# A change to a kernel

A Trainium2 kernel in raw Bass. Each change is traced through the code before it is run; then its result is given, and at the end why.

## The inputs

From the reference program:

~~~python
kernel_name = 'mk_gnn_ffn_d4_gnn_r8_fc1d30'
~~~

The reference program's inputs, by name, type and shape:

~~~text
x: float32 [512, 512]
src: int32 [8704]
dst: int32 [8704]
edge_attr_2: float32 [8704, 2]
edge_weight: float32 [8704]
L0_gnn_Wq: float32 [512, 512]
L0_gnn_bq: float32 [512]
L0_gnn_Wk: float32 [512, 512]
L0_gnn_bk: float32 [512]
L0_gnn_Wv: float32 [512, 512]
L0_gnn_bv: float32 [512]
L0_gnn_Wo: float32 [512, 512]
L0_gnn_bo: float32 [512]
L0_ffn_ln1_g: float32 [512]
L0_ffn_ln1_b: float32 [512]
L0_ffn_Wq: float32 [512, 512]
L0_ffn_bq: float32 [512]
L0_ffn_Wk: float32 [512, 512]
L0_ffn_bk: float32 [512]
L0_ffn_Wv: float32 [512, 512]
L0_ffn_bv: float32 [512]
L0_ffn_Wo: float32 [512, 512]
L0_ffn_bo: float32 [512]
L0_ffn_gate_W: float32 [512, 8]
L0_ffn_gate_b: float32 [8]
L0_ffn_W1: float32 [8, 512, 2048]
L0_ffn_b1: float32 [8, 2048]
L0_ffn_W2: float32 [8, 2048, 512]
L0_ffn_b2: float32 [8, 512]
L1_gnn_Wl: float32 [3, 512, 512]
L1_gnn_bl: float32 [3, 512]
L1_gnn_Wr: float32 [3, 512, 512]
L1_gnn_br: float32 [3, 512]
L1_gnn_We: float32 [3, 2, 512]
L1_gnn_att: float32 [3, 512]
L1_gnn_b_out: float32 [3, 512]
L1_gnn_gamma: float32 [3, 512]
L1_gnn_beta: float32 [3, 512]
L1_ffn_ln_g: float32 [512]
L1_ffn_ln_b: float32 [512]
L1_ffn_attn_w: float32 [512, 512]
L1_ffn_attn_b: float32 [512]
L1_ffn_gate_w: float32 [8, 512]
L1_ffn_fc1_w: float32 [8, 2048, 512]
L1_ffn_fc1_b: float32 [8, 2048]
L1_ffn_fc2_w: float32 [8, 512, 2048]
L1_ffn_fc2_b: float32 [8, 512]
L1_ffn_next_w: float32 [512, 512]
L1_ffn_next_b: float32 [512]
L2_gnn_weight: float32 [512, 512]
L2_gnn_bias: float32 [512]
L2_ffn_gate_w: float32 [512, 16]
L2_ffn_w1: float32 [16, 512, 256]
L2_ffn_b1: float32 [16, 256]
L2_ffn_w2: float32 [16, 256, 512]
L2_ffn_b2: float32 [16, 512]
L2_ffn_sw1: float32 [512, 256]
L2_ffn_sb1: float32 [256]
L2_ffn_sw2: float32 [256, 512]
L2_ffn_sb2: float32 [512]
L3_gnn_gate_W: float32 [512, 4]
L3_gnn_gate_b: float32 [4]
L3_gnn_Wl: float32 [4, 2, 512, 512]
L3_gnn_bl: float32 [4, 2, 512]
L3_gnn_Wr: float32 [4, 2, 512, 512]
L3_ffn_router_w: float32 [8, 512]
L3_ffn_w_gate: float32 [8, 512, 1024]
L3_ffn_w_up: float32 [8, 512, 1024]
L3_ffn_w_down: float32 [8, 1024, 512]
~~~

## The kernel

This version passes the check below. Parts that the changes do not touch are left out, as marked.

~~~python
from contextlib import ExitStack
import concourse.bass as bass
import numpy as np
from concourse import mybir
F32 = mybir.dt.float32
F16 = mybir.dt.float16
BF16 = mybir.dt.bfloat16
I32 = mybir.dt.int32
U32 = mybir.dt.uint32
ALU = mybir.AluOpType
ACT = mybir.ActivationFunctionType
AX = mybir.AxisListType
P = 128
N = 512
D = 512
T = N // P
EDGES = 8704
ET = EDGES // P
EB = ET + T
EA = EB + T
# ... lines 21 to 27 left out
DEEP = 8
FAR_AHEAD = 16
QUAD = 4
LAG = QUAD + 1
WORD = 8
EW = -(-EA // WORD)
EX_SCALE = 16384.0
class Ticker:
    def __init__(self, sem):
        self.sem, self.base = sem, 0
# ... lines 38 to 45 stand in the diff
    def link(self, ins):
        self.n += 1
        ins.then_inc(self.t.sem, 1)
        self.eng.wait_ge(self.t.sem, self.t.at(self.n) + self.loop)
    def close(self, total=None):
        self.t.base += self.n if total is None else total
def later(step, first):
    return not isinstance(step, int) or step >= first
def rows_of(w):
    return w.rearrange("(k p) n -> p k n", p=P)
def bcast(v, n=P):
    return v.rearrange("(a d) -> a d", a=1).to_broadcast([n, v.shape[0]])
# ... lines 58 to 63 stand in the diff
def constants(k, edges):
    with k.nc.Block() as block:
        @block.gpsimd
        def _(gp):
            ch = Chain(gp, k.pool_step)
            gp.iota(k.ramp_i, pattern=[[1, N]], base=0, channel_multiplier=0)
            gp.iota(k.node_i[:], pattern=[[P, T]], base=0, channel_multiplier=1).then_inc(k.ready.sem, 1)
# ... lines 71 to 80 left out
        def _(sp):
            for to, frm in ((k.raw_src[:], k.i["src"].rearrange("(p j) -> p j", p=P)),
                            (k.raw_dst[:], k.i["dst"].rearrange("(p j) -> p j", p=P)),
                            (k.drawn_ea[:], k.i["edge_attr_2"].rearrange("(p j) c -> p j c", p=P)),
                            (k.drawn_ew[:], k.i["edge_weight"].rearrange("(p j) -> p j", p=P))):
                sp.dma_start(to, frm).then_inc(k.loaded.sem, 16)
            sp.dma_start(k.X[:], rows_of(k.i["x"])).then_inc(k.slot[0].sem, 16)
# ... lines 88 to 99 left out
class EdgeSort:
    def __init__(self, k, c, c_sort):
        self.k = k
        self.slot = sb(c_sort, k, "slots", [P, ET], I32, "right")
        self.pay = sb(c_sort, k, "payload", [P, ET, WORDS], side="right")
        self.tot = sb(c_sort, k, "tot", [P, T], side="right")
        self.back = sb(c, k, "back", [P, EB, WORDS])
        self.sent = 0
# ... lines 108 to 114 left out
        self.slot_f, self.own = sb(c, k, "slot_f", [P, ET]), sb(c, k, "own", [P, EW * WORD])
        self.word = sb(c, k, "word", [P, EW])
    def vector(self, v):
        k, dst, ge, m, rank = self.k, self.dst, self.ge, self.m, self.rank
        off, n_b, tiles, end, slot_f, own = self.off, self.n_b, self.tiles, self.end, self.slot_f, self.own
        ch = Chain(v, k.dve_step)
# ... lines 121 to 200 left out
def split3(v, ch, parts, value, rest):
    ch.link(v.tensor_copy(parts[0], value))
    ch.link(v.tensor_tensor(rest, value, parts[0], ALU.subtract))
    ch.link(v.tensor_copy(parts[1], rest))
    ch.link(v.tensor_tensor(rest, rest, parts[1], ALU.subtract))
    return v.tensor_copy(parts[2], rest)
def clear_banks(pe, k, banks):
# ... lines 208 to 217 stand in the diff
        parts = sb(c, k, "parts", [P, ET, 7], BF16)
        rest = sb(c, k, "rest", [P, ET, 2])
# ... lines 220 to 224 left out
        with nc.Block() as block:
            @block.sync
            def _(sp):
                sp.dma_start(k.edges_d.rearrange("(p j) c -> p (j c)", p=P), edges.back[:].rearrange("p j c -> p (j c)")
                             ).then_inc(k.stored[0].sem, 16)
                sp.wait_ge(k.slot[0].sem, k.slot[0].at(16))
                sp.wait_ge(k.stored[0].sem, k.stored[0].at(16))
            @block.vector
            def _(v):
# ... lines 234 to 240 left out
                def step(i, u):
                    if later(i, 2):
                        v.wait_ge(k.mm.sem, k.mm.at(i - 1))
                    v.tensor_scalar(oh_s[u][:], k.ramp[:], k.drawn_src[:, bass.ds(i, 1)], None, ALU.is_equal)
                    v.tensor_scalar(oh_d[u][:], k.ramp[:], k.drawn_dst[:, bass.ds(i, 1)], None,
                                    ALU.is_equal).then_inc(k.ready.sem, 1)
# ... lines 247 to 252 left out
            def _(pe):
                def step(i, u, first=False, last=False):
# ... lines 255 to 271 left out
        with nc.Block() as block:
            @block.scalar
            def _(a):
                for t in range(T):
                    a.activation(k.C[:, t, :], k.ps[:, t, :], ACT.Copy).then_inc(k.copied.sem, 1)
            @block.vector
            def _(v):
# ... lines 279 to 293 left out
                last.then_inc(k.ready.sem, 1)
                v.wait_ge(k.mm.sem, k.mm.at(1))
                v.wait_ge(k.copied.sem, k.copied.at(T))
# ... lines 297 to 299 left out
                ch.link(v.tensor_reduce(k.has_out[:], k.C[:], AX.X, ALU.max))
                ch.link(v.tensor_scalar(k.has_out[:], k.has_out[:], 0.0, None, ALU.is_gt))
                ch.close()
            @block.tensor
            def _(pe):
                pe.wait_ge(k.ready.sem, k.ready.at(1))
                for t in range(T):
                    m = pe.matmul(k.ps[:, T, t * P:(t + 1) * P], k.ones[:], diag[:, t, :], start=True, stop=True)
                m.then_inc(k.mm.sem, 1)
        done((k.mm, 1), (k.ready, 1), (k.copied, T))
def layernorm(k, x, rows, cols, gain=None, relu=False, early=None, gain_loaded=None):
    nc = k.nc
    with ExitStack() as c:
        stats = sb(c, k, "stats", [P, T, 6])
        mv = sb(c, k, "mv", [P, T, 2])
        rstd = sb(c, k, "rstd", [P, T])
        with nc.Block() as block:
            if early is not None:
                @block.sync
                def _(sp):
                    early(sp)
            @block.vector
            def _(v):
# ... lines 323 to 328 left out
                last.then_inc(k.ready.sem, 1)
                v.wait_ge(k.copied.sem, k.copied.at(1))
# ... lines 331 to 344 left out
                for t in range(T):
                    steps[-1](t).then_inc(k.tp.sem, 1)
# ... lines 347 to 349 left out
                ch.close()
            @block.scalar
            def _(a):
                a.wait_ge(k.ready.sem, k.ready.at(1))
                a.activation(rstd[:], mv[:, :, 1], ACT.Sqrt, bias=k.eps[:, 0:1]).then_inc(k.copied.sem, 1)
                for f in (0, 2):
                    a.wait_ge(k.mm.sem, k.mm.at(f + 1))
                    a.activation(cols[:, f, :], k.ps[:, f, :], ACT.Copy)
            @block.tensor
            def _(pe):
                for t in range(T):
                    pe.wait_ge(k.tp.sem, k.tp.at(t + 1))
                    for f in range(T):
                        m = pe.transpose(k.ps[:, f, t * P:(t + 1) * P], rows[:, t, f * P:(f + 1) * P], k.ident[:])
                        if t == T - 1:
                            m.then_inc(k.mm.sem, 1)
        done((k.ready, 1), (k.copied, 1), (k.mm, T), (k.tp, T))
def mm_rows(pe, k, bank, cols, w, start=True, stop=True):
    for t in range(T):
        for f in range(T):
            m = pe.matmul(k.ps[:, bank + t, :], cols[:, f, t * P:(t + 1) * P], w[:, f, :],
                          start=start and f == 0, stop=stop and f == T - 1)
    return m
def mm_cols(pe, k, bank, w, cols, start=True, stop=True):
# ... lines 374 to 378 left out
def attention(k, w, mask, base, out, more=None):
# ... lines 380 to 382 left out
    with ExitStack() as c:
        W = [sb(c, k, f"w{j}", [P, T, D]) for j in range(4)]
# ... lines 385 to 390 left out
        def weights(sp):
            for dst, src in ((bq[:], w["bq"]), (bk[:], w["bk"]), (bv[:], bcast(w["bv"])), (bo[:], bcast(w["bo"]))):
                sp.dma_start(dst, src).then_inc(k.loaded.sem, 16)
            for j, m in enumerate((w["Wq"], w["Wk"], w["Wv"], w["Wo"])):
                sp.dma_start(W[j][:], rows_of(m)).then_inc(k.slot[j].sem, 16)
            if more is not None:
                more(sp)
        layernorm(k, k.X, k.N, k.NT, early=weights)
        with nc.Block() as block:
            @block.tensor
            def _(pe):
# ... lines 402 to 439 left out
                def weigh(n):
# ... lines 441 to 483 left out
            def _(v):
# ... lines 485 to 516 left out
                for t in range(T):
                    last = v.tensor_tensor(out[:, t, :], base[:, t, :], bo[:], ALU.add)
# ... lines 519 to 558 left out
class Routing:
    def __init__(self, k, c, cols, gate, bias, width, how, choices):
        self.k, self.cols, self.gate, self.bias, self.width, self.how = k, cols, gate, bias, width, how
# ... lines 562 to 568 left out
        self.at = sb(c, k, "at", [P, T, 8], U32)
# ... lines 570 to 576 left out
    def tensor(self, pe, bank=0):
# ... lines 578 to 584 left out
    def vector(self, v, bank=0):
        k, width, how, choices = self.k, self.width, self.how, self.choices
        lg, mx, sm, top, at, atf, masks, wt = (self.lg, self.mx, self.sm, self.top, self.at, self.atf, self.masks,
                                               self.wt)
        ch = Chain(v, k.dve_step)
# ... lines 590 to 613 left out
        for q in range(choices):
            last = v.tensor_tensor(masks[:, :, q, :], k.ramp_f[:, 0:8].unsqueeze(1).to_broadcast([P, T, 8]),
# ... lines 616 to 619 left out
        else:
            v.tensor_tensor(sm[:], top[:, :, 1], top[:, :, 0], ALU.subtract).then_inc(k.gate_ready.sem, 1)
# ... lines 622 to 633 left out
    def done(self):
        k = self.k
        done((k.gate_loaded, 32 if self.bias is not None else 16), (k.gate_mm, 1), (k.gate_ready, 1), (k.gate_exped, 1))
class RoutedFfn:
    def __init__(self, k, c, r, rows, granules, w, hidden, gated, spread, result, beside=None, spare=None):
        self.k, self.r, self.rows, self.granules, self.w, self.gated, self.beside = k, r, rows, granules, w, gated, beside
        self.spread, self.result = spread[0:granules * P, :], result[0:granules * P, :]
        self.HT, self.half, self.ins = hidden // P, hidden // 2, 2 if gated else 1
        self.quads = self.HT // T
        ins, HT, G, choices = self.ins, self.HT, granules, r.choices
        self.W1 = [[sb(c, k, "w1", [P, T, hidden]) for _ in range(ins)] for _ in range(2)]
        self.W2 = [sb(c, k, "w2", [P, HT, D]) for _ in range(2)]
        self.b1 = None if gated else [sb(c, k, "b1", [P, HT]) for _ in range(2)]
        self.b2 = None if gated else [sb(c, k, "b2", [P, D]) for _ in range(2)]
        self.tok = [sb(c, k, "tok", [P, D]) for _ in range(2)]
# ... lines 649 to 659 left out
        self.own, self.own_i = sb(c, k, "own", [P, G + 1]), sb(c, k, "own_i", [P, G + 1], I32)
# ... lines 661 to 664 left out
    def early(self, sp):
# ... lines 666 to 676 left out
        for at, ticker in ((0, k.ffn_first[u]), (half, k.ffn_second[u])):
# ... lines 678 to 703 left out
    def sync(self, sp):
        k = self.k
        n_first, n_second, n_third = self.counts()
        def step(g):
# ... lines 708 to 730 left out
    def tensor(self, pe):
# ... lines 732 to 750 left out
        def step(g):
# ... lines 752 to 788 left out
    def scalar(self, a):
# ... lines 790 to 792 left out
        def step(g):
# ... lines 794 to 811 left out
    def places(self, v):
        k, r, G, choices = self.k, self.r, self.granules, self.r.choices
        ch = Chain(v, k.dve_step)
# ... lines 815 to 819 left out
        n_e, before = k.ps[:, 2, 0:EXPERTS], k.ones[:, 0:EXPERTS]
# ... lines 821 to 827 left out
        for q in range(choices):
            last = v.tensor_tensor(self.pick[:, :, q, :], r.masks[:, :, q, :], self.pos[:], ALU.mult)
# ... lines 830 to 839 left out
    def vector(self, v):
# ... lines 841 to 843 left out
        def step(g):
            u = g % 2
            v.wait_ge(k.ffn_turned.sem, k.ffn_turned.at(g + 1))
            if g:
                v.wait_ge(k.ffn_mm.sem, k.ffn_mm.at(quads * g))
            v.tensor_copy(self.tokT[:].rearrange("p k n -> p (k n)"), k.ps[:, 0, :]).then_inc(k.ffn_cols.sem, 1)
# ... lines 850 to 882 left out
        ch = Chain(v, k.dve_step)
        for q in range(self.r.choices):
            for t in range(T):
                v.wait_ge(k.ffn_back[q][t].sem, k.ffn_back[q][t].at(16))
                last = v.scalar_tensor_tensor(k.X[:, t, :], self.back[q][:, t, :], self.r.wt[:, t, q:q + 1],
# ... lines 888 to 911 left out
    def run(self):
# ... lines 913 to 915 left out
            def _(sp):
                self.sync(sp)
            @block.gpsimd
            def _(gp):
                self.pool(gp)
            @block.tensor
            def _(pe):
                self.tensor(pe)
            @block.scalar
            def _(a):
                self.scalar(a)
            @block.vector
            def _(v):
                self.vector(v)
        self.r.done()
        halves = ((G + 1) // 2, G // 2)
        done(*[(t[u], n * halves[u]) for t, n in zip((k.ffn_first, k.ffn_second, k.ffn_third, k.ffn_tok, k.ffn_stored),
# ... lines 933 to 935 left out
             (k.ffn_sent, 16 * T * choices), (k.ffn_turned, G), (k.ffn_cols, G), (k.ffn_mm, quads * G),
             (k.ffn_hidden, quads * G), (k.ffn_out, G), (k.ffn_y, G), (k.ffn_act, quads * G if self.gated else 0))
class Gat:
    LAYERS = 3
    QUADS = EA // QUAD
    GROUP = 4 * P
    JOBS = 3 + QUADS
    def __init__(self, k, c, c_edges, edges, ahead):
# ... lines 944 to 950 stand in the diff
        (self.dst_out, self.dst_turned, self.dst_rows, self.ea_parts, self.job, self.job_v, self.job_a, self.squared
         ) = sems("dst_out", "dst_turned", "dst_rows", "ea_parts", "job", "job_v", "job_a", "squared")
        (self.stats, self.root, self.normed, self.turned, self.cols, self.xl_done, self.xr_done, self.rows_ready,
         self.rows_stored, self.xr_parts) = sems(
             "stats", "root", "normed", "gat_turned", "gat_cols", "xl_done", "xr_done", "rows_ready", "rows_stored",
             "xr_parts")
        (self.product, self.relued, self.summed, self.dotted, self.linear, self.logit, self.low, self.pens
         ) = sems("product", "relued", "summed", "dotted", "linear", "logit", "low", "pens")
        (self.low_turned, self.low_parts, self.looked_up, self.shifted, self.exped, self.halves, self.chosen,
         self.high, self.added) = sems("low_turned", "low_parts", "looked_up", "shifted", "gat_exped", "halves",
                                       "chosen", "high", "added")
        (self.tile_out, self.tile_turned, self.tile_cols, self.aggregated
         ) = sems("tile_out", "tile_turned", "tile_cols", "aggregated")
        self.oht, self.pen = [sb(c, k, n, [P, EA * P], BF16) for n in ("oht", "pen")]
        self.eaT = sb(c, k, "eaT", [P, self.QUADS * P], BF16)
        self.we = sb(c, k, "we", [P, 3, D], BF16)
        self.pick = sb(c, k, "pick", [P, EA, T])
        self.dst_far = sb(c, k, "dst_far", [P, EA])
        self.XL = sb(c, k, "XL", [P, T, D + 1])
        self.W = [sb(c, k, "w", [P, T, D]) for _ in range(2)]
# ... lines 971 to 976 left out
        self.eac, self.L, self.sdot, self.me = [sb(c, k, n, [P, EA]) for n in ("eac", "L", "sdot", "me")]
# ... lines 978 to 980 left out
        self.mv, self.st = sb(c, k, "mv", [P, T, 2]), sb(c, k, "st", [P, T, 6])
        self.rstd, self.den = sb(c, k, "rstd", [P, T]), sb(c, k, "den", [P, T])
# ... lines 983 to 985 left out
        weights = [room[:, 0:3072]] * 2 + [self.oht[:, 0:6144].bitcast(F32)]
        self.os, self.dh, self.dl = [[[w[:, b + u * n // 2:b + (u + 1) * n // 2].bitcast(F16) for u in range(DEEP)]
                                      for w in weights] for b, n in ((0, N), (DEEP * N // 2, P), (DEEP * (N + P) // 2, P))]
# ... lines 989 to 1001 left out
    def at(self, words, i, width):
        x, s = words[i // WORD], 2 * (i % WORD) - {P: 0, D: 2}[width]
        return (x >> s if s > 0 else x << -s if s < 0 else x) & (width * (T - 1))
    def words(self, eng):
# ... lines 1006 to 1141 left out
    def edge_products(self, pe, l):
        k = self.k
        words = self.words(pe)
# ... lines 1145 to 1147 left out
        for two in range(0, EA, 2):
# ... lines 1149 to 1159 left out
            for i in (two, two + 1):
                bank = k.ps[:, (i + T) % DEEP, :]
# ... lines 1162 to 1186 left out
        words = self.words(pe)
# ... lines 1188 to 1202 left out
        def weigh(t):
            pe.wait_ge(self.tile_cols.sem, self.tile_cols.at(T * l + t + 1))
            for s in range(T):
                m = pe.matmul(k.ps[:, T + t, :], self.A[l][t][:, s * P:(s + 1) * P], self.XL[:, s, 0:D],
                              start=(s == 0), stop=(s == T - 1))
            m.then_inc(self.aggregated.sem, 1)
# ... lines 1209 to 1268 left out
    def empty_jobs(self, a):
        k = self.k
        for n in range(self.JOBS):
# ... lines 1272 to 1278 left out
            else:
# ... lines 1280 to 1283 left out
                a.activation(self.oht[:, q * self.GROUP:(q + 1) * self.GROUP], sq, ACT.Relu, scale=-1.0,
                             bias=k.ones[:, 0:1]).then_inc(self.job_a.sem, 1)
    def vector(self, v):
        k = self.k
        self.ch = ch = Chain(v, k.dve_step)
# ... lines 1289 to 1311 left out
        k, ch = self.k, self.ch
# ... lines 1313 to 1330 left out
        k, ch = self.k, self.ch
# ... lines 1332 to 1354 left out
        k, ch = self.k, self.ch
# ... lines 1356 to 1365 left out
    def edge_logits(self, v, l):
        k, H = self.k, EA // 2
        words = self.words(v)
# ... lines 1369 to 1378 left out
        def linear(i):
# ... lines 1380 to 1387 left out
        def lowest(i):
# ... lines 1389 to 1394 left out
            low = self.M[:, bass.ds(at, P)]
# ... lines 1396 to 1418 left out
    def edge_weights(self, v, l):
        k, ch, h = self.k, self.ch, EA // 2
# ... lines 1421 to 1428 left out
        for half in range(2):
            v.wait_ge(self.looked_up.sem, self.looked_up.at(2 * l + half + 1))
            last = v.tensor_tensor(self.prod[:, half * h:(half + 1) * h], k.ps[:, 1 + half, 0:h * 12].rearrange(
# ... lines 1432 to 1451 left out
        k, ch = self.k, self.ch
# ... lines 1453 to 1467 left out
    def finish(self, v, l, t):
        k, ch = self.k, self.ch
        self.normalise(v, l + 1, t, k.N)
        if l == self.LAYERS - 1:
            if t == 0:
                v.wait_ge(self.gain_rows.sem, self.gain_rows.at(32 * (l + 1)))
            v.wait_ge(self.normed.sem, self.normed.at(T * (l + 1) + t + 1))
# ... lines 1475 to 1477 left out
def gat(k, edges, ahead):
    with ExitStack() as c:
        g = Gat(k, c, c, edges, ahead)
        with k.nc.Block() as block:
            @block.sync
            def _(sp):
                g.sync(sp)
            @block.gpsimd
            def _(gp):
                g.pool(gp)
            @block.tensor
            def _(pe):
                g.tensor(pe)
            @block.scalar
            def _(a):
                g.scalar(a)
            @block.vector
            def _(v):
                g.vector(v)
        done((k.pool_step, 1), (k.counted, 2), (k.ranked, 1), (k.scattered, 16 * ET), (k.sorted, 16),
             *[(k.pool_slot[u], 48 * ((EA - u + FAR_AHEAD - 1) // FAR_AHEAD)) for u in range(FAR_AHEAD)])
def load(k, pairs):
    with k.nc.Block() as block:
        @block.sync
        def _(sp):
            for dst, src in pairs:
                sp.dma_start(dst, src).then_inc(k.loaded.sem, 16)
            sp.wait_ge(k.loaded.sem, k.loaded.at(16 * len(pairs)))
    done((k.loaded, 16 * len(pairs)))
class Positional:
    FF = 2048
    HT = FF // P
    def __init__(self, k, c):
        self.k, self.c = k, c
        room = sb(c, k, "w1", [P, 2 * T * self.FF], side="right")
        self.room = room[:]
        self.W1 = [room[:, u * T * self.FF:(u + 1) * T * self.FF].rearrange("p (f n) -> p f n", f=T) for u in range(2)]
# ... lines 1515 to 1518 left out
    def load_first(self, sp, j, q=None):
# ... lines 1520 to 1525 left out
    def load_second(self, sp, j, q=None):
# ... lines 1527 to 1532 left out
def positional_ffn(k, c, x):
# ... lines 1534 to 1541 left out
    with ExitStack() as c:
        XA = sb(c, k, "xa", [P, T, N])
# ... lines 1544 to 1548 left out
        with ExitStack() as c2:
            gb = [sb(c2, k, "gb", [P, D]) for _ in range(2)]
            N2, N2T = XA, sb(c2, k, "n2t", [P, T, D])
            W = sb(c2, k, "w", [P, T, D])
# ... lines 1553 to 1567 left out
                def _(pe):
                    pe.wait_ge(k.loaded.sem, k.loaded.at(64))
                    mm_cols(pe, k, 0, W, N2T).then_inc(k.mm.sem, 1)
                @block.vector
                def _(v):
                    v.wait_ge(k.mm.sem, k.mm.at(1))
                    for t in range(T):
                        for m in range(2):
                            v.scalar_tensor_tensor(by_expert(XA[:, t, :], m), by_token(k.ps[:, t, :], m),
                                                   ab[:, t:t + 1], by_token(k.NT[:, t, :], m), ALU.add, ALU.add)
            done((k.mm, 1), (k.loaded, 64))
        with ExitStack() as c2:
# ... lines 1580 to 1583 left out
            with nc.Block() as block:
# ... lines 1585 to 1641 left out
                def _(a):
                    for n in range(T * PAIRS):
# ... lines 1644 to 1647 left out
                        for s in range(T):
                            for u in range(2):
                                m = a.activation(hT[:, T * q + s, u * SL:(u + 1) * SL],
                                                 k.ps[:, 4 + q % 2, s * P + u * SL:s * P + (u + 1) * SL], ACT.Gelu,
                                                 bias=b1[:, 2 * (n // T) + u, T * q + s:T * q + s + 1])
# ... lines 1653 to 1678 left out
        W, o = XA, sb(c, k, "o", [P, T, D])
        with nc.Block() as block:
            @block.tensor
            def _(pe):
                pe.wait_ge(k.loaded.sem, k.loaded.at(16))
                mm_rows(pe, k, 0, YT, W).then_inc(k.mm.sem, 1)
            @block.vector
            def _(v):
                v.wait_ge(k.mm.sem, k.mm.at(1))
                for t in range(T):
                    v.tensor_tensor(o[:, t, :], k.ps[:, t, :], nb[:], ALU.add).then_inc(k.ready.sem, 1)
                for t in range(T):
                    v.wait_ge(k.copied.sem, k.copied.at(t + 1))
                    v.tensor_tensor(k.X[:, t, :], k.X[:, t, :], o[:, t, :], ALU.add)
            @block.scalar
            def _(a):
                for t in range(T):
                    a.wait_ge(k.ready.sem, k.ready.at(t + 1))
                    a.activation(o[:, t, :], o[:, t, :], ACT.Gelu).then_inc(k.copied.sem, 1)
# ... lines 1698 to 1788 stand in the diff
    GROUPS = E // GE
    AHEAD = 3
    def __init__(self, k, c):
# ... lines 1792 to 1806 left out
    def early(self, sp):
# ... lines 1808 to 1827 left out
        val, at, at_f = sb(c, k, "val", [E, CAP]), sb(c, k, "at", [E, CAP], U32), sb(c, k, "at_f", [E, CAP])
# ... lines 1829 to 1836 left out
        layernorm(k, k.X, k.N, k.NT, early=lambda sp: x.group(sp, 2))
        with nc.Block() as block:
            @block.sync
            def _(sp):
                sp.dma_start(rows_of(k.rows_d), k.N[:]).then_inc(k.stored[0].sem, 16)
                sp.wait_ge(k.mm.sem, k.mm.at(1))
                sp.wait_ge(k.out.sem, k.out.at(1))
                x.group(sp, 3)
# ... lines 1845 to 2014 left out
def sage(k):
    nc, i_ = k.nc, k.i
    E = 4
    with ExitStack() as c:
# ... lines 2019 to 2023 left out
        W = [[sb(c, k, "w", [P, T, D]) for _ in range(4)] for _ in range(2)]
        b0 = [sb(c, k, "b0", [P, T]) for _ in range(2)]
        b1 = [sb(c, k, "b1", [P, D]) for _ in range(2)]
        def weights(sp, e, u):
# ... lines 2028 to 2039 left out
        layernorm(k, k.X, k.N, k.NT, early=loads)
        with nc.Block() as block:
            @block.tensor
            def _(pe):
                r.tensor(pe, 4)
                mm_cols(pe, k, 0, k.N, k.Cn).then_inc(k.mm.sem, 1)
            @block.scalar
            def _(a):
                r.scalar(a)
                a.wait_ge(k.mm.sem, k.mm.at(1))
                for t in range(T):
                    a.activation(A0[:, t, :], k.ps[:, t, :], ACT.Copy)
# ... lines 2052 to 2062 left out
        with nc.Block() as block:
# ... lines 2064 to 2070 left out
            def _(sp):
                for e in range(2, E):
                    sp.wait_ge(k.heads.sem, k.heads.at(e - 1))
                    weights(sp, e, e % 2)
            @block.tensor
            def _(pe):
                def step(e, u, j):
# ... lines 2078 to 2101 left out
            def _(a):
                def step(e, u, j):
                    for t in range(T):
                        a.wait_ge(k.mm.sem, k.mm.at(t + 1) + e * T)
                        m = a.activation(H1[:, t, :], k.ps[:, t, :], ACT.Relu, bias=b0[u][:, t:t + 1])
                    m.then_inc(k.copied.sem, 1)
                walk(a, step)
            @block.vector
            def _(v):
                ch = Chain(v, k.dve_step)
                def step(e, u, j):
                    ch.n, ch.loop = 2 * T * u, j * (4 * T)
                    for t in range(T):
                        v.wait_ge(k.tp.sem, k.tp.at(t + 1) + e * T)
                        m = v.tensor_copy(PR[:, t, :], k.ps[:, T + t, :])
                    m.then_inc(k.ready.sem, 1)
                    for t in range(T):
# ... lines 2119 to 2122 left out
                        m = v.tensor_tensor(k.X[:, t, :], k.X[:, t, :], o[:, t, :], ALU.add)
                    m.then_inc(k.heads.sem, 1)
                    v.wait_ge(k.heads.sem, k.heads.at(1) + e)
                walk(v, step)
                ch.close(2 * T * E)
        done((k.heads, E), (k.slot[0], 48 * E), (k.slot[1], 48 * E), (k.mm, T * E), (k.copied, E), (k.ready, E),
# ... lines 2129 to 2142 stand in the diff
        k.pos_first, k.pos_second = [[[Ticker(c.enter_context(nc.semaphore(f"{n}{u}{q}"))) for q in range(T)]
                                      for u in range(2)] for n in ("position_first", "position_second")]
        k.gate_loaded, k.gate_mm, k.gate_ready, k.gate_exped = [Ticker(c.enter_context(nc.semaphore(n))) for n in (
            "gate_loaded", "gate_mm", "gate_ready", "gate_exped")]
        k.gain_loaded = Ticker(c.enter_context(nc.semaphore("gain_loaded")))
        k.hidden_turned, k.ec_shared, k.ec_bias = [Ticker(c.enter_context(nc.semaphore(n))) for n in (
            "hidden_turned", "choice_shared", "choice_bias")]
        k.ec_first, k.ec_second = [[Ticker(c.enter_context(nc.semaphore(f"{n}{j}"))) for j in range(3)]
                                   for n in ("choice_first", "choice_second")]
        k.ffn_first, k.ffn_second, k.ffn_third, k.ffn_tok, k.ffn_stored = [
            [Ticker(c.enter_context(nc.semaphore(f"{n}{u}"))) for u in range(2)] for n in (
                "ffn_first", "ffn_second", "ffn_third", "ffn_tok", "ffn_stored")]
        k.ffn_back = [[Ticker(c.enter_context(nc.semaphore(f"ffn_back{q}{t}"))) for t in range(T)] for q in range(2)]
        (k.emptied, k.chosen, k.ranks, k.placed_tokens, k.owned, k.ffn_sent, k.ffn_turned, k.ffn_cols, k.ffn_mm,
         k.ffn_hidden, k.ffn_out, k.ffn_y, k.ffn_act) = [Ticker(c.enter_context(nc.semaphore(n))) for n in (
             "emptied", "chosen_experts", "ranks", "placed_tokens", "owned", "ffn_sent", "ffn_turned", "ffn_cols", "ffn_mm",
             "ffn_hidden", "ffn_out", "ffn_y", "ffn_act")]
        k.stored = [Ticker(c.enter_context(nc.semaphore(f"stored{j}"))) for j in range(2)]
        k.ps = c.enter_context(nc.psum_tensor("ps", [P, 8, 512], F32))
        k.psb = k.ps[:].bitcast(BF16)
        k.X, k.N, k.NT, k.Cn = [sb(c, k, n, [P, T, D]) for n in ("X", "N", "NT", "Cn")]
        k.ident, k.ones, k.before = [sb(c, k, n, [P, P]) for n in ("ident", "ones", "before")]
        k.identb, k.onesb, k.beforeb = [sb(c, k, n, [P, P], BF16) for n in ("identb", "onesb", "beforeb")]
        k.zrow, k.ramp_f, k.ramp = sb(c, k, "zrow", [P, N]), sb(c, k, "ramp_f", [P, N]), sb(c, k, "ramp", [P, N], F16)
        k.node_i, k.node_f = sb(c, k, "node_i", [P, T], I32), sb(c, k, "node_f", [P, T])
        k.src_i, k.own = sb(c, k, "src_i", [P, EA], I32), sb(c, k, "own", [P, EA], I32)
        k.words = sb(c, k, "words", [P, EW], I32)
        k.ew, k.zero16 = sb(c, k, "ew", [P, EB]), sb(c, k, "zero16", [P, N], BF16)
        k.src_f, k.dst_f = sb(c, k, "src_f", [P, EA]), sb(c, k, "dst_f", [P, EA])
        k.ea = sb(c, k, "ea", [P, EA, 2])
        k.inv_deg, k.has_out = sb(c, k, "inv_deg", [P, T]), sb(c, k, "has_out", [P, T])
        k.eps = sb(c, k, "eps", [P, 1])
# ... lines 2175 to 2180 left out
        spread, result = [nc.dram_tensor(n, (G3 * P, D), F32).ap() for n in ("spread_d", "result_d")]
# ... lines 2182 to 2227 left out
        layernorm(k, k.X, k.N, k.NT, early=ffn.early)
# ... lines 2229 to 2233 left out
        def _(sp):
            sp.dma_start(rows_of(y), k.X[:]).then_inc(k.stored[0].sem, 16)
            sp.wait_ge(k.stored[0].sem, k.stored[0].at(16))
def kernel(**inputs):
# ... lines 2238 to 2242 left out
    def turned(w):
# ... lines 2244 to 2255 left out
    unused = {"L0_gnn_bq", "L0_gnn_bk", "L0_ffn_bq", "L0_ffn_bk", "L0_ffn_b1", "L1_ffn_attn_b", "L1_ffn_attn_w",
# ... lines 2257 to 2265 left out
~~~

## The check

Each version is built for the chip and then run in the instruction-level simulator with its race detector on. The run must end, and the outputs must be finite and agree with the reference within bounds. A version can fail by a data race, a semaphore race, a deadlock, NaN or inf, wrong values, a read of memory that it has not written, or a refusal by the build. The simulator fills memory that was never written with NaN and refuses most reads of bytes that still belong to an earlier tile.

## Change 1, to the kernel above

~~~diff
--- before.py
+++ after.py
@@ -38,8 +38,8 @@
     def at(self, n):
         return self.base + n
 class Kernel:
-    def __init__(self, nc, inputs):
-        self.nc, self.i, self.uid = nc, inputs, 0
+    def __init__(self, nc, inputs, c):
+        self.nc, self.i, self.uid, self.c, self.unused = nc, inputs, 0, c, []
 class Chain:
     def __init__(self, eng, ticker):
         self.eng, self.t, self.n, self.loop = eng, ticker, 0, 0
@@ -58,6 +58,13 @@
 def sb(c, k, name, shape, dt=F32, side=None):
     k.uid += 1
     return c.enter_context(k.nc.sbuf_tensor(f"{name}_{k.uid}", shape, dt, side=side))
+def signals(c, k, *names):
+    new = len(names) - len(k.unused)
+    own = [k.unused.pop() for _ in names[max(new, 0):]]
+    for n in names[0:max(new, 0)]:
+        own.append(Ticker(k.c.enter_context(k.nc.semaphore(n))))
+    c.callback(k.unused.extend, own)
+    return own
 def done(*pairs):
     for ticker, n in pairs:
         ticker.base += n
@@ -208,10 +215,6 @@
     for b in banks:
         m = pe.matmul(k.ps[:, b, :], k.zero16[:, 0:P], k.zero16[:], start=True, stop=True)
     return m
-def dst_tiles(eng, k, i, n=4):
-    return k.nc.values_load_multi_w_load_instructions(
-        k.own[0:1, bass.ds(i, n)], engines=(eng.engine,), min_val=0, max_val=T - 1,
-        skip_runtime_bounds_check_because="a sum of three comparisons, and 0..3 for the self loops")[1]
 def adjacency(k, edges):
     nc = k.nc
     with ExitStack() as c:
@@ -944,7 +947,7 @@
         self.k, self.edges, self.ahead = k, edges, ahead
         nc = k.nc
         def sems(*names):
-            return [Ticker(c.enter_context(nc.semaphore(n))) for n in names]
+            return signals(c, k, *names)
         (self.vectors, self.gain_rows, self.gain_cols, self.we_in, self.we_split, self.we_stored, self.we_loaded
          ) = sems("gat_vectors", "gain_rows", "gain_cols", "we_in", "we_split", "we_stored", "we_loaded")
         self.matrix = sems("gat_wl", "gat_wr")
@@ -1698,91 +1701,151 @@
         done((k.mm, 1), (k.ready, T), (k.copied, T), (k.loaded, 16))
 def graph_conv(k, beside):
     nc = k.nc
+    AHEAD = 12
     with ExitStack() as c:
+        (k.conv_stats, k.weights_split, k.conv_root, k.conv_normed, k.placed, k.conv_ready, k.conv_turned, k.conv_cols_v,
+         k.conv_cols_a, k.weighed, k.conv_added, k.conv_out, k.sup_out, k.at_a, k.at_v) = signals(
+             c, k, "conv_stats", "weights_split", "conv_root", "conv_normed", "placed", "conv_ready", "conv_turned",
+             "conv_cols_v", "conv_cols_a", "weighed", "conv_added", "conv_out", "sup_out", "at_a", "at_v")
         W, bias = sb(c, k, "w", [P, T, D]), sb(c, k, "bias", [P, D])
-        sup = sb(c, k, "sup", [P, T, D])
-        AT = sb(c, k, "at", [P, T, N])
+        sup, AT = sb(c, k, "sup", [P, T, D]), sb(c, k, "at", [P, T, N])
         rest = sb(c, k, "rest", [P, EB])
         wp = [sb(c, k, "wp", [P, EB], BF16) for _ in range(3)]
         wf = [sb(c, k, "wf", [P, EB]) for _ in range(3)]
-        os_ = [sb(c, k, "os", [P, N], BF16) for _ in range(4)]
-        dw = [[sb(c, k, "dw", [P, P], BF16) for _ in range(3)] for _ in range(4)]
-        def weights(sp):
-            sp.dma_start(W[:], rows_of(k.i["L2_gnn_weight"])).then_inc(k.loaded.sem, 16)
-            sp.dma_start(bias[:], bcast(k.i["L2_gnn_bias"])).then_inc(k.loaded.sem, 16)
-        layernorm(k, k.X, k.N, k.NT, early=weights)
+        os_ = [sb(c, k, "os", [P, N], BF16) for _ in range(AHEAD)]
+        od = [sb(c, k, "od", [P, P], BF16) for _ in range(AHEAD)]
+        dw = [[sb(c, k, "dw", [P, P], BF16) for _ in range(3)] for _ in range(AHEAD)]
+        stats, mv = sb(c, k, "stats", [P, T, 6]), sb(c, k, "mv", [P, T, 2])
+        rstd = sb(c, k, "rstd", [P, T])
+        def by_vector(i):
+            return 0 if i % 4 == 3 else 1
         with nc.Block() as block:
             @block.sync
             def _(sp):
+                sp.dma_start(W[:], rows_of(k.i["L2_gnn_weight"])).then_inc(k.loaded.sem, 16)
+                sp.dma_start(bias[:], bcast(k.i["L2_gnn_bias"])).then_inc(k.loaded.sem, 16)
                 beside.early(sp)
-            @block.tensor
-            def _(pe):
-                pe.wait_ge(k.loaded.sem, k.loaded.at(32))
-                mm_rows(pe, k, 4, k.NT, W).then_inc(k.mm.sem, 1)
             @block.vector
             def _(v):
                 ch = Chain(v, k.dve_step)
+                for t in range(T):
+                    last = v.bn_stats(stats[:, t, :], k.X[:, t, :])
+                ch.link(last)
+                for t in range(T):
+                    last = v.bn_aggr(mv[:, t, :], stats[:, t, :])
+                last.then_inc(k.conv_stats.sem, 1)
                 ch.link(split3(v, ch, [w[:] for w in wp], k.ew[:], rest[:]))
                 for q in range(3):
-                    v.tensor_copy(wf[q][:], wp[q][:])
+                    last = v.tensor_copy(wf[q][:], wp[q][:])
+                last.then_inc(k.weights_split.sem, 1)
+                v.wait_ge(k.conv_root.sem, k.conv_root.at(1))
+                ch.link(v.reciprocal(rstd[:], rstd[:]))
+                for t in range(T):
+                    v.tensor_scalar(k.N[:, t, :], k.X[:, t, :], mv[:, t, 0:1], rstd[:, t:t + 1],
+                                    ALU.subtract, ALU.mult).then_inc(k.conv_normed.sem, 1)
+                v.wait_ge(k.weights_split.sem, k.weights_split.at(1))
+                def place(i):
+                    u = i % AHEAD
+                    if i >= AHEAD:
+                        v.wait_ge(k.conv_added.sem, k.conv_added.at(i - AHEAD + 1))
+                    col = slice(i, i + 1)
+                    v.tensor_scalar(od[u][:], k.ramp[:, 0:P], k.dst_f[:, col], None, ALU.is_equal
+                                    ).then_inc(k.placed.sem, 1)
+                    m = v.tensor_scalar(os_[u][:], k.ramp[:], k.src_f[:, col], None, ALU.is_equal)
+                    for q in range(by_vector(i)):
+                        m = v.tensor_scalar(dw[u][q][:], k.ramp[:, 0:P], k.dst_f[:, col], wf[q][:, col],
+                                            ALU.is_equal, ALU.mult)
+                    m.then_inc(k.conv_ready.sem, 1)
+                for i in range(4):
+                    place(i)
+                for f in (1, 3):
+                    v.wait_ge(k.conv_turned.sem, k.conv_turned.at(f + 1))
+                    v.tensor_copy(k.NT[:, f, :], k.ps[:, f, :]).then_inc(k.conv_cols_v.sem, 1)
+                for i in range(4, EB):
+                    place(i)
+                v.wait_ge(k.loaded.sem, k.loaded.at(32))
+                for t in range(T):
+                    last = v.tensor_tensor(k.X[:, t, :], k.X[:, t, :], bias[:], ALU.add)
+                ch.link(last)
+                for f in (1, 3):
+                    if f == 1:
+                        v.wait_ge(k.conv_added.sem, k.conv_added.at(EB))
+                    v.tensor_copy(AT[:, f, :], k.ps[:, f, :]).then_inc(k.at_v.sem, 1)
+                for t in range(T):
+                    v.wait_ge(k.conv_out.sem, k.conv_out.at(T + t + 1))
+                    v.tensor_tensor(k.X[:, t, :], k.X[:, t, :], k.ps[:, T + t, :], ALU.add)
                 ch.close()
             @block.scalar
             def _(a):
-                a.wait_ge(k.mm.sem, k.mm.at(1))
-                for t in range(T):
-                    a.activation(sup[:, t, :], k.ps[:, T + t, :], ACT.Copy)
-        done((k.mm, 1), (k.loaded, 32))
-        with nc.Block() as block:
-            @block.vector
-            def _(v):
-                def step(i, u):
-                    if later(i, 4):
-                        v.wait_ge(k.mm.sem, k.mm.at(-3) + i)
-                    col = bass.ds(i, 1)
-                    v.tensor_scalar(os_[u][:], k.ramp[:], k.src_f[:, col], None, ALU.is_equal)
-                    for q in range(3):
-                        m = v.tensor_scalar(dw[u][q][:], k.ramp[:, 0:P], k.dst_f[:, col], wf[q][:, col],
-                                            ALU.is_equal, ALU.mult)
-                    m.then_inc(k.ready.sem, 1)
-                for u in range(4):
-                    step(u, u)
-                with v.Fori(1, EB // 4) as j:
-                    for u in range(4):
-                        step(j * 4 + u, u)
+                a.wait_ge(k.conv_stats.sem, k.conv_stats.at(1))
+                a.activation(rstd[:], mv[:, :, 1], ACT.Sqrt, bias=k.eps[:, 0:1]).then_inc(k.conv_root.sem, 1)
+                def weigh(i):
+                    u = i % AHEAD
+                    if i >= AHEAD:
+                        a.wait_ge(k.conv_added.sem, k.conv_added.at(i - AHEAD + 1))
+                    a.wait_ge(k.placed.sem, k.placed.at(i + 1))
+                    for q in range(by_vector(i), 3):
+                        m = a.activation(dw[u][q][:], od[u][:], ACT.Copy, scale=wf[q][:, i:i + 1])
+                    m.then_inc(k.weighed.sem, 1)
+                a.wait_ge(k.weights_split.sem, k.weights_split.at(1))
+                weigh(0)
+                for f in (0, 2):
+                    a.wait_ge(k.conv_turned.sem, k.conv_turned.at(f + 1))
+                    a.activation(k.NT[:, f, :], k.ps[:, f, :], ACT.Copy).then_inc(k.conv_cols_a.sem, 1)
+                for i in range(1, EB):
+                    weigh(i)
+                    if i % 4 == 0 and i // 4 <= T:
+                        t = i // 4 - 1
+                        a.wait_ge(k.conv_out.sem, k.conv_out.at(t + 1))
+                        a.activation(sup[:, t, :], k.ps[:, T + t, :], ACT.Copy).then_inc(k.sup_out.sem, 1)
+                a.wait_ge(k.conv_added.sem, k.conv_added.at(EB))
+                for f in (0, 2):
+                    a.activation(AT[:, f, :], k.ps[:, f, :], ACT.Copy).then_inc(k.at_a.sem, 1)
             @block.tensor
             def _(pe):
+                for t in range(T):
+                    pe.wait_ge(k.conv_normed.sem, k.conv_normed.at(t + 1))
+                    for f in range(T):
+                        m = pe.transpose(k.ps[:, f, t * P:(t + 1) * P], k.N[:, t, f * P:(f + 1) * P], k.ident[:])
+                        if t == T - 1:
+                            m.then_inc(k.conv_turned.sem, 1)
+                pe.wait_ge(k.loaded.sem, k.loaded.at(32))
+                pe.wait_ge(k.conv_cols_v.sem, k.conv_cols_v.at(2))
+                pe.wait_ge(k.conv_cols_a.sem, k.conv_cols_a.at(2))
+                words = [pe.value_load(k.words[0:1, w:w + 1], min_val=0, max_val=P * T ** WORD - 1)
+                         for w in range(EB // WORD)]
                 clear_banks(pe, k, range(T))
-                with pe.Fori(0, EB // 4) as j:
-                    own = dst_tiles(pe, k, j * 4)
-                    for u in range(4):
-                        i, b = j * 4 + u, own[u]
-                        pe.wait_ge(k.ready.sem, k.ready.at(1) + i)
-                        for q in range(3):
-                            m = pe.matmul(k.ps[:, bass.ds(b, 1), :].rearrange("p a n -> p (a n)"), dw[u][q][:],
-                                          os_[u][:], start=False, stop=True, skip_group_check=True)
-                        m.then_inc(k.mm.sem, 1)
-        done((k.mm, EB), (k.ready, EB))
-        with nc.Block() as block:
-            @block.scalar
-            def _(a):
-                for t in range(T):
-                    m = a.activation(AT[:, t, :], k.ps[:, t, :], ACT.Copy)
-                m.then_inc(k.copied.sem, 1)
-            @block.tensor
-            def _(pe):
-                pe.wait_ge(k.copied.sem, k.copied.at(1))
-                mm_rows(pe, k, 4, AT, sup).then_inc(k.mm.sem, 1)
-            @block.vector
-            def _(v):
-                ch = Chain(v, k.dve_step)
-                for t in range(T):
-                    last = v.tensor_tensor(k.X[:, t, :], k.X[:, t, :], bias[:], ALU.add)
-                ch.link(last)
-                v.wait_ge(k.mm.sem, k.mm.at(1))
-                for t in range(T):
-                    v.tensor_tensor(k.X[:, t, :], k.X[:, t, :], k.ps[:, T + t, :], ALU.add)
-                ch.close()
-        done((k.mm, 1), (k.copied, 1))
+                def add(i):
+                    u, s = i % AHEAD, 2 * (i % WORD) - 2
+                    x = words[i // WORD]
+                    at = (x >> s if s > 0 else x << -s if s < 0 else x) & (N * (T - 1))
+                    pe.wait_ge(k.conv_ready.sem, k.conv_ready.at(i + 1))
+                    pe.wait_ge(k.weighed.sem, k.weighed.at(i + 1))
+                    for q in range(3):
+                        m = pe.matmul(k.ps[:, 0:T, :].rearrange("p b n -> p (b n)")[:, bass.ds(at, N)], dw[u][q][:],
+                                      os_[u][:], start=False, stop=True, skip_group_check=True)
+                    m.then_inc(k.conv_added.sem, 1)
+                for t in range(T):
+                    for f in range(T):
+                        m = pe.matmul(k.ps[:, T + t, :], k.NT[:, f, t * P:(t + 1) * P], W[:, f, :],
+                                      start=(f == 0), stop=(f == T - 1))
+                    m.then_inc(k.conv_out.sem, 1)
+                    for i in range(4 * t, 4 * t + 4):
+                        add(i)
+                for i in range(4 * T, EB):
+                    add(i)
+                pe.wait_ge(k.sup_out.sem, k.sup_out.at(T))
+                for f in range(T):
+                    here = (k.at_v, k.at_a)[f % 2 == 0]
+                    pe.wait_ge(here.sem, here.at(f // 2 + 1))
+                    for t in range(T):
+                        m = pe.matmul(k.ps[:, T + t, :], AT[:, f, t * P:(t + 1) * P], sup[:, f, :],
+                                      start=(f == 0), stop=(f == T - 1))
+                        if f == T - 1:
+                            m.then_inc(k.conv_out.sem, 1)
+        done((k.loaded, 32), (k.conv_stats, 1), (k.weights_split, 1), (k.conv_root, 1), (k.conv_normed, T), (k.placed, EB), (k.conv_ready, EB),
+             (k.conv_turned, T), (k.conv_cols_v, 2), (k.conv_cols_a, 2), (k.weighed, EB), (k.conv_added, EB), (k.conv_out, 2 * T), (k.sup_out, T),
+             (k.at_a, 2), (k.at_v, 2))
 class ExpertChoice:
     E, CAP, FF = 16, 32, 256
     HT, GE = FF // P, P // CAP
@@ -2129,14 +2192,13 @@
              (k.tp, T * E), (k.out, T * E))
 def program(nc, i, y):
     with ExitStack() as c:
-        k = Kernel(nc, i)
-        (k.loaded, k.mm, k.ready, k.copied, k.maxed, k.exped, k.probs, k.tp, k.av, k.heads, k.out, k.gathered,
+        k = Kernel(nc, i, c)
+        (k.loaded, k.mm, k.ready, k.copied, k.maxed, k.exped, k.probs, k.tp, k.av, k.heads, k.out,
          k.dve_step, k.pool_step, k.valued) = [Ticker(c.enter_context(nc.semaphore(n))) for n in (
-             "loaded", "mm", "ready", "copied", "maxed", "exped", "probs", "tp", "av", "heads", "out", "gathered",
+             "loaded", "mm", "ready", "copied", "maxed", "exped", "probs", "tp", "av", "heads", "out",
              "dve_step", "pool_step", "valued")]
         k.slot = [Ticker(c.enter_context(nc.semaphore(f"slot{j}"))) for j in range(6)]
         k.pool_slot = [Ticker(c.enter_context(nc.semaphore(f"pool_slot{j}"))) for j in range(FAR_AHEAD)]
-        k.pool_stored = [Ticker(c.enter_context(nc.semaphore(f"pool_stored{j}"))) for j in range(2)]
         k.turned = [Ticker(c.enter_context(nc.semaphore(f"turned{j}"))) for j in range(2)]
         k.counted, k.ranked, k.scattered, k.sorted = [Ticker(c.enter_context(nc.semaphore(n))) for n in (
             "counted", "ranked", "scattered", "sorted")]
~~~

### Trace

1. The hunks in order.
   - `Kernel.__init__` gains `c` and an empty list `unused`.
   - New `signals`: pops tickers from `k.unused`, creates the rest on `k.c`, and hands them back by `c.callback(k.unused.extend, own)`.
   - `dst_tiles` is removed (it read `k.own`).
   - In `Gat`, `sems` now returns `signals(c, k, *names)`.
   - `graph_conv` is rewritten as one Block: 15 tickers, 12-deep `os_`, `od`, `dw`, an inlined layernorm, PSUM banks 0..7, and PE offsets from `k.words`.
   - `program` passes `c` and drops `gathered` and `pool_stored`.

2. Sizes. EDGES = 8704 gives ET = 68, EB = 72, EA = 76, EW = 10. `EB // WORD` = 9 words covers i = 0..71 and stays inside the 10 columns of `k.words`. `os_` grows from 4 to 12 KiB per partition, `dw` from 3 to 9 KiB, and `od` adds 3 KiB. The allocations of `beside` are left out in part, so no total can be formed.

3. Index of `add(i)`. `s = 2 * (i % WORD) - 2`, with mask 512 * 3. At i = 0, s = -2, so x << 2. At i = 1, x itself is masked. At i = 71, i % 8 = 7 and s = 12. `Gat.at` with width D uses the same shift and mask on the same words. The masked value is one of 0, 512, 1024, 1536, so the 512-column slice stays within banks 0..3, one bank each. Closed.

4. Layernorm part. `bn_stats` is linked before `bn_aggr`, and the last `bn_aggr` raises `conv_stats`. ScalarE waits for 1, writes `rstd` and raises `conv_root`. VectorE waits for that and links the reciprocal before `k.N`. `wf` has `weights_split` behind it on both readers. By its counts alone this part is ordered.

5. Could the ring of 12 be overwritten early? `place(12)` waits `conv_added.at(1)`, raised after the three matmuls of tile 0. Those matmuls wait `weighed.at(1)`, so `od[0]` was read too. At i = 71 the wait is at 60, the adder of tile 59, the same slot 11. Closed by `k.conv_added.at(i - AHEAD + 1)`, if the base is true.

6. Could PE and ScalarE block each other? PE raises `conv_out` 1, adds tiles 0..3, raises 2, and so on. ScalarE, after `weigh(4)`, waits `conv_out` 1; after `weigh(16)` it waits 4, reached after adds 0..11. Every one of those adds needs only tiles already weighed. VectorE copies columns 1 and 3 after four placements, and PE needs them before the first add. No cycle.

7. PSUM. Transposes fill banks 0..3. `clear_banks` comes after `conv_cols_v` 2 and `conv_cols_a` 2, so every reader is finished. Banks 4..7 are rewritten only after `sup_out.at(T)`. The last read of bank 4 + t waits `conv_out` 4 + t + 1, when PE has moved to later banks. Clearing with `start=True` over the whole bank sets the bits, and `start=False` then adds onto zeros, consistent with the `has_written` account on the Trainium skill's PSUM page.

8. All of these orders rest on each ticker's `base` equalling the value of its semaphore at entry. Where do the 15 tickers come from? `gat` finishes the edge sort: its `done` closes `k.counted`, `k.ranked`, `k.scattered` and `k.sorted`. `graph_conv` reads the sorted `k.src_f`, `k.dst_f`, `k.ew` and `k.words`, so it runs after `gat`. `Gat` takes 7 + 2 + 8 + 10 + 8 + 9 + 4 = 48 names in the printed calls. When its `ExitStack` closes, the 48 tickers go into `k.unused`.

9. What are their bases then? `done` after the Block in `gat` lists only `k.pool_step`, `k.counted`, `k.ranked`, `k.scattered`, `k.sorted` and `k.pool_slot`. It names none of the `self.` tickers. They were private and dropped before, so base 0 harmed nothing. Now the same objects return with base 0, while their semaphores hold what `gat` left. `signals` neither clears a semaphore nor moves a base. `graph_conv` does close its own 15 at the end, which shows that bases are carried across Blocks and not reset by them. A base could in principle be advanced in lines left out of `Gat`, but the printed close of `gat` is the place where every engine has been traced, and it does not do so.

10. Which tickers are popped? Callbacks run last-in first-out, so the first group of `Gat` lies at the end of `unused`. Here `new = 15 - 48 = -33`, so all 15 are popped: `conv_stats` is `gat_`'s `we_loaded`, `weights_split` is `we_stored`, `conv_root` is `we_split`, `conv_normed` is `we_in`, `placed` is `gain_cols`, `conv_ready` is `gain_rows`, `conv_turned` is `vectors`, `conv_cols_v` and `conv_cols_a` are the two `matrix` tickers, `weighed` is `squared`, and `conv_added` is `job_a`.

11. Values. `finish` waits `self.gain_rows.at(32 * (l + 1))` at the last layer, l = 2, so `gain_rows` has reached at least 96. `conv_ready.at(i + 1)` asks 1..72 on base 0, and every one is met at entry. `conv_added` is `job_a`, which `empty_jobs` increments on ScalarE, so it also starts above zero. `we_loaded` is named for a load; where it is raised is left out, yet a nonzero value there makes `conv_stats.at(1)` true at once.

12. Consequence at the first waits. With `we_loaded` already raised, ScalarE passes `a.wait_ge(k.conv_stats.sem, k.conv_stats.at(1))` at Block entry and reads `mv` while VectorE still computes `bn_stats` and later writes `mv`. Nothing orders the two accesses. Later PE's wait on `conv_ready` orders nothing between VectorE's writes of `os_` and its matmul reads; this case rests on the printed 96.

13. How is it met? The old increments ended in an earlier Block, so no two live increments compete for the wait. What is broken is the ordering of memory accesses, which the race detector reports as unordered accesses to `mv`, or to `k.N`, `rstd`, `dw`, `os_`. A read of unwritten `mv` could show instead as an unwritten read, because the bytes may not have been written yet.

14. Remaining hunks. No printed line uses `gathered`, `pool_stored` or `dst_tiles` any more. The semaphore peak does not rise, since three are dropped and the conv reuses 15 of the 48.

15. Weighing. The conv's own ordering holds by count, but the reused tickers carry base 0 over nonzero semaphores, which defeats its waits on every schedule. The forecast is a data race in `graph_conv`, first between VectorE and ScalarE over the layernorm statistics, with an unwritten read or a semaphore race as the less likely first report.

Verdict before the run: it fails with a data race (chance of passing: 7 in 100).

### Result

The version read memory that it had not written, or went out of bounds.

~~~text
RuntimeError: Attempt to read data for sbuf tensor mv_273 (id: 278) accessed memory that's potentially conflicting with
  - w1_136 (line 60, 
~~~

## Trying a fix

Steps 9 to 13 found it: `mv_273` is `graph_conv`'s `mv`, read before `bn_aggr` wrote bytes last held by `w1_136`; the message is cut after that owner. Gat's returned tickers lack closed bases, and their totals rest on left-out lines, so `graph_conv` must borrow tickers that printed `done` calls close.

~~~diff
--- before.py
+++ after.py
@@ -1703,4 +1703,6 @@
     nc = k.nc
     AHEAD = 12
+    k.unused = [k.mm, k.ready, k.copied, k.tp, k.heads, k.gate_mm, k.gate_ready, k.gate_exped, k.ffn_turned, k.ffn_cols,
+                k.ffn_mm, k.ffn_hidden, k.ffn_out, k.ffn_y, k.ffn_act]
     with ExitStack() as c:
         (k.conv_stats, k.weights_split, k.conv_root, k.conv_normed, k.placed, k.conv_ready, k.conv_turned, k.conv_cols_v,
~~~

The list holds exactly 15 idle compute tickers, so `signals` pops all of them, creates no semaphore and never reaches Gat's stale ones. Their bases carry over, and the closing `done` of `graph_conv` advances each before later users run. The risks are a left-out use that leaves one of them unclosed, a use by `beside.early`, and a second fault in the conv or in SBUF space that the early read hid. Passing is more likely than not. Chance of passing: 82 in 100.

The patched version passed the check.

The run confirms that `graph_conv` passes once its 15 tickers have true bases; the patched version was not run on a chip. It does not show which instruction read too early. The message gives only the name `mv_273`, and `layernorm` and `Gat` also have a tile of the name `mv`; that it is the tile of `graph_conv` is inferred from the patch, which changes only the tickers that `graph_conv` takes. That the 15 tickers were idle there also rests in part on left-out lines, and only the pass supports it. The fault is cured and no wait is added. "`graph_conv` must borrow" is too strong: closing Gat's tickers would also do. Given up is the reuse of Gat's 48 semaphores, which stay allocated on `k.c`. `gat` still returns them unclosed, and that place needs mending. After `graph_conv` the 15 borrowed tickers also stay in `k.unused`, although their other users still hold them by name, so a later caller of `signals` that runs beside such a user could share a semaphore with it.

## Why change 1 failed

The rule comes from the code: `at(n)` is `base + n`, so a reused ticker needs its base at the count its semaphore holds. Before the change `graph_conv` waited on `k.mm`, `k.ready` and `k.copied`, whose users close them with `done(...)`.

On a chip. The Trainium skill's architecture page says engines synchronise only through semaphores, so a wait already met lets ScalarE use stale bytes. Not run.

The trace in hindsight. Steps 8 to 12 reach the cause, and their pop order recounts correctly. Steps 13 and 15, and with them the verdict of a data race, rank the reports wrongly: step 13 names unordered accesses first and allows an unwritten read only as something that "could show instead", and step 15 calls it the "less likely first report".

Step 12 already had ScalarE passing its wait at entry, and `mv` is a new `sb(...)` tile whose only writer is the late `bn_aggr`. If `we_loaded` was raised, as is likely, ScalarE has no further wait before its read, while VectorE has four `bn_stats` and a linked wait before the first write. The check refuses most reads of bytes that still belong to an earlier tile, as it did one of `mv` here, so the refused read follows on that schedule.

Step 4's "ordered" held only by its own counts, as it said. The patched version passed with the conv's own waits unchanged, so no second fault showed.

To carry over. When semaphores become pooled, check that at each reuse a ticker's base equals the count that its semaphore holds, whether the last user advanced the base or the semaphore and the base were both reset. If a stale wait guards the first read of a fresh tile, compare what reader and writer must do first: the read may be refused as unwritten before any race is reported.
